# A change to a kernel

A Trainium2 kernel in raw Bass. Each change is traced through the code before it is run; then its result is given, and at the end why.

## The inputs

From the reference program:

~~~python
kernel_name = 'mk_xattn_ffn_d1_seqx_r2_6e24f9'
~~~

The reference program's inputs, by name, type and shape:

~~~text
x: float32 [16, 512, 1024]
ctx_512: float32 [16, 512, 256]
L0_xattn_Wc: float32 [1024, 1024]
L0_xattn_bc: float32 [1024]
L0_ffn_gate_kernel: float32 [1024, 32]
L0_ffn_gate_proj: float32 [32, 1024, 384]
L0_ffn_up_proj: float32 [32, 1024, 384]
L0_ffn_down_proj: float32 [32, 384, 1024]
~~~

## The kernel

This version passes the check below. Parts that the changes do not touch are left out, as marked.

~~~python
import concourse.bass as bass
from concourse import mybir
from contextlib import ExitStack
F32 = mybir.dt.float32
F32R = mybir.dt.float32r
BF16 = mybir.dt.bfloat16
I32 = mybir.dt.int32
U32 = mybir.dt.uint32
ALU = mybir.AluOpType
ACT = mybir.ActivationFunctionType
AX = mybir.AxisListType
P = 128
EPS = 1e-5
TOP_K = 8
HEAD_DIM = 64
GROUP_HEADS = 4
SLOT_ROWS = 512
SHORT, HALF_TILE = 384, 256
DMA_RING = 8192
def wait(eng, sem, value):
    if isinstance(value, int) and value <= 0:
        return
    eng.wait_ge(sem, value)
class Chain:
    def __init__(self, eng, sem, before):
        self.eng, self.sem, self.before, self.n = eng, sem, before, 0
    def then(self, instruction):
        instruction.then_inc(self.sem, 1)
        self.n += 1
        self.eng.wait_ge(self.sem, self.before + self.n)
def moe_block(nc, x, ctx_in, Wc, bc, gate_w, gate_proj, up_proj, down_proj, out):
    B, S, D = x.shape
    CD = ctx_in.shape[2]
    E, _, M = gate_proj.shape
    T = B * S
    DC = D // P
    MC = M // P
    TC = ctx_in.shape[1] // P
    SC = S // P
    H = D // HEAD_DIM
    G = H // GROUP_HEADS
    HALF = 512
    NH = D // HALF
    TILES = T // P
    PAD_ROW = T
    TABLE_PAD = E * T
# ... lines 47 to 52 stand in the diff
    x_rows = x.rearrange("b s d -> (b s) d")
    ctx_v = ctx_in.rearrange("b (c p) d -> p b c d", p=P)
    down_v = down_proj.rearrange("e (c p) d -> e p c d", p=P)
    xn_dram = nc.dram_tensor("xn_rows", (T + SLOT_ROWS, D), F32, kind="Internal").ap()
    table = nc.dram_tensor("slot_table", (TABLE_ROWS, 2), I32, kind="Internal").ap()
    sched_dram = nc.dram_tensor("tile_schedule", (SCHED, 4), I32, kind="Internal").ap()
    top = ExitStack()
    with top:
        def sb(ctx, name, shape, dt):
            return ctx.enter_context(nc.sbuf_tensor(name, shape, dt))
        def sem(name):
            return top.enter_context(nc.semaphore(name))
        banks = [top.enter_context(nc.psum_tensor(f"bank{n}", [P, 512], F32)) for n in range(8)]
        ident = sb(top, "ident", [P, P], F32)
        slot_base = sb(top, "slot_base", [P, E], F32)
        expert_base = sb(top, "expert_base", [P, E], F32)
        attention_mem = ExitStack()
        with attention_mem:
            WcT_hi = sb(attention_mem, "WcT_hi", [P, DC, D], F32R)
            WcT_lo = sb(attention_mem, "WcT_lo", [P, DC, D], F32R)
# ... lines 73 to 79 left out
            setup_stage(nc, sb, sem, banks, Wc, bc, gate_w, xn_dram, table, out, ident, ident_r, before_bf,
                        ones_bf, gate_sb, bias_row, iota_e, token_id, slot_base, expert_base, WcT_hi, WcT_lo,
                        D=D, DC=DC, E=E, T=T, TABLE_ROWS=TABLE_ROWS)
# ... lines 83 to 110 left out
            NEWTON_STEPS = 3
# ... lines 112 to 127 left out
            S_BANK, PT_BANK, O_BANK, MISC = banks[0:2], banks[2:4], banks[4:6], banks[6:8]
# ... lines 129 to 174 left out
            def all_tiles(eng, tile):
                for s in range(SC):
                    tile(Tile(0, s))
                with eng.Fori(1, B - 1) as b:
                    for s in range(SC):
                        tile(Tile(b, s))
                for s in range(SC):
                    tile(Tile(B - 1, s))
# ... lines 183 to 191 left out
            def _(sp):
                def store(j):
# ... lines 194 to 196 left out
                    sp.dma_start(xn_dram[bass.ds(j * P, P), :], xn2[:, :]).then_inc(xn2_stored, 16)
# ... lines 198 to 204 left out
                def tile(t):
                    load_x(t)
                    if t.back2:
                        store(t.i - 2)
                    if t.s == 2 and not (isinstance(t.b, int) and t.b == B - 1):
                        load_ctx(t.b + 1)
# ... lines 211 to 217 left out
            def _(pool):
                def hold(semaphore, value):
                    if isinstance(value, int) and value <= 0:
                        return
                    pool.wait_ge(semaphore, value)
                    pool.sem_inc(fence["pool"], 1)
                def factors(f, mv, scale, chain, before, signal):
# ... lines 225 to 234 left out
                    for n in range(NEWTON_STEPS):
                        last = n == NEWTON_STEPS - 1
# ... lines 237 to 245 left out
                def queries_lo(i, s):
# ... lines 247 to 249 left out
                    pool.tensor_tensor(x_t[s][:, :], x_t[s][:, :], bias_row[:, :], ALU.add).then_inc(xbias_ready, 1)
# ... lines 251 to 254 left out
                def scatter(j):
                    hold(entry_ready, j + 1)
                    for k in range(TOP_K):
                        pool.indirect_dma_start(
                            out=table, out_offset=bass.IndirectOffsetOnAxis(ap=slot_i[:, k:k + 1], axis=0),
                            in_=entry[:, k, :], in_offset=None, bounds_check=TABLE_ROWS - 1, oob_is_err=True,
                        ).then_inc(table_written, 16)
                def tile(t):
                    if t.next:
                        factors1(t.i + 1)
                        queries_lo(t.i + 1, t.next_s)
                    if t.back1:
                        factors2(t.i - 1)
                    if t.back2:
                        scatter(t.i - 2)
# ... lines 270 to 275 left out
                pool.wait_ge(table_written, 16 * TOP_K * TILES)
            @block.scalar
            def _(act):
# ... lines 279 to 288 left out
                def copy_queries(i, s, n):
                    act.wait_ge(qt_done, 4 * i + n + 1)
                    act.activation(qT[s % 2][:, 4 * n:4 * n + 4, :], MISC[n % 2][:, :].rearrange("p (h t) -> p h t", h=4),
                                   ACT.Copy).then_inc(qt_copied, 1)
# ... lines 293 to 297 left out
                def copy_keys(b, g):
                    act.wait_ge(kt_done, G * b + g + 1)
                    act.activation(kT[:, g, :], O_BANK[g % 2][:, :], ACT.Copy).then_inc(kt_copied, 1)
# ... lines 301 to 309 left out
                def copy_probs_hi(i, h):
# ... lines 311 to 314 left out
                    act.activation(pT_hi[g % 2][:, :, k, :], PT_BANK[h % 2][:, :].rearrange("p (c t) -> p c t", c=TC),
                                   ACT.Copy).then_inc(pthi_copied, 1)
                def copy_out_low(i, g):
                    act.wait_ge(pv_done, G * i + g + 1)
                    wait(act, osum_ready, 2 * (G * i + g))
                    act.activation(o_low[:, :], O_BANK[g % 2][HEAD_DIM:P, :], ACT.Copy).then_inc(olow_copied, 1)
                def split_out_hi(i, g):
# ... lines 322 to 324 left out
                    act.activation(oT_hi[:, 2 * g:2 * g + 2, :], o_sum[:, :, :], ACT.Copy).then_inc(othi_ready, 1)
# ... lines 326 to 331 left out
                def copy_xn2(j, n):
# ... lines 333 to 335 left out
                    act.activation(xn2T[:, 4 * n:4 * n + 4, :], MISC[n][:, :].rearrange("p (c t) -> p c t", c=4),
                                   ACT.Copy).then_inc(xt2_copied, 1)
# ... lines 338 to 342 left out
                def tile(t):
                    i = t.i
                    for h in range(H):
                        if h + 1 in ACT_HEADS:
                            normalise_probs(i, h + 1)
                        copy_probs_hi(i, h)
                        if h + AHEAD < H:
                            exponent(i, h + AHEAD)
                        elif t.next:
                            exponent(i + 1, h + AHEAD - H)
                        if h in OUT_SUM and (t.back1 or not OUT_SUM[h][0]):
                            copy_out_low(i - OUT_SUM[h][0], OUT_SUM[h][1])
                        if h in OUT_SPLIT and (t.back1 or not OUT_SPLIT[h][0]):
                            split_out_hi(i - OUT_SPLIT[h][0], OUT_SPLIT[h][1])
                        for b, g, is_values in values_and_keys_at(t, h):
                            if is_values:
                                values_hi(b, g)
                            else:
                                copy_keys(b, g)
                        if h == CHOOSE[0] and t.back2:
                            top_exponent(i - 2)
                        if h == NEXT_NORM and t.next:
                            normalise1(i + 1, t.next_s)
                        if h == NEXT_SPLIT and t.next:
                            queries_hi(i + 1)
                        if h in NEXT_QUERIES and t.next:
                            copy_queries(i + 1, t.next_s, NEXT_QUERIES.index(h))
                        if h == NORM2 and t.back1:
                            normalise2(i - 1)
                        if h in TRANSPOSE2 and t.back1:
                            copy_xn2(i - 1, TRANSPOSE2.index(h))
# ... lines 374 to 393 left out
            def _(dve):
# ... lines 395 to 432 left out
                def sum_out(i, g):
                    dve.wait_ge(olow_copied, G * i + g + 1)
                    wait(dve, otlo_ready, G * i + g)
                    for r in range(2):
                        hi, low = (o.rearrange("p (a two t) -> p a two t", two=2, t=P)[:, :, r, :]
                                   for o in (O_BANK[g % 2][0:HEAD_DIM, :], o_low[:, :]))
                        dve.tensor_tensor(o_sum[HEAD_DIM * r:HEAD_DIM * (r + 1), :, :], hi, low, ALU.add).then_inc(osum_ready, 1)
# ... lines 440 to 443 left out
                def residual(j, n, s):
                    cols = slice(n * HALF, (n + 1) * HALF)
# ... lines 446 to 450 left out
                    dve.tensor_tensor(x2[:, cols], MISC[n][:, :], x_t[s][:, cols], ALU.add).then_inc(x2_ready, 1)
# ... lines 452 to 476 left out
                def place(j):
# ... lines 478 to 484 left out
                    wait(dve, table_written, 16 * TOP_K * j)
# ... lines 486 to 564 left out
            def _(pe):
                def transpose_queries(i, n):
# ... lines 567 to 573 left out
                    for k in range(4):
                        last = nc.tensor.transpose(MISC[n % 2][:, k * P:(k + 1) * P].bitcast(F32R),
                                                   xq[:, 4 * n + k, :, :].rearrange("p two d -> p (two d)"), ident_r[:, :])
                    last.then_inc(qt_done, 1)
                def transpose_keys(b, g):
                    pe.wait_ge(vlo_ready, G * b + g + 1)
                    wait(pe, osum_ready, 2 * (G * (SC * b - 1) + g + 1))
                    for c in range(TC):
                        last = nc.tensor.transpose(O_BANK[g % 2][:, c * P:(c + 1) * P].bitcast(F32R),
                                                   v[:, c, g, :, :].rearrange("p two d -> p (two d)"), ident_r[:, :])
                    last.then_inc(kt_done, 1)
# ... lines 585 to 595 left out
                def transpose_probs(i, h):
                    if h in ACT_HEADS:
                        pe.wait_ge(probs_ready_act, len(ACT_HEADS) * i + ACT_HEADS.index(h) + 1)
# ... lines 599 to 602 left out
                    for c in range(TC):
                        last = nc.tensor.transpose(PT_BANK[h % 2][:, c * P:(c + 1) * P], probs[h % 4][:, c * P:(c + 1) * P],
                                                   ident[:, :])
                    last.then_inc(pt_done, 1)
                def values(b, s, i, g, cs):
# ... lines 608 to 618 left out
                    for c in cs:
                        for p in (pT_hi, pT_lo):
                            last = nc.tensor.matmul(O_BANK[g % 2][:, :], v[:, c, g, :, :].rearrange("p two d -> p (two d)"),
                                                    p[g % 2][:, c, :, :].rearrange("p h t -> p (h t)"),
                                                    start=(c == 0 and p is pT_hi), stop=(c == TC - 1 and p is pT_lo))
                    if cs[-1] == TC - 1:
                        last.then_inc(pv_done, 1)
                def project(j, n, cs):
# ... lines 627 to 630 left out
                    for c in cs:
                        if c % 2 == 0:
                            pe.wait_ge(otlo_ready, G * j + c // 2 + 1)
                        for o, w in ((oT_hi, WcT_hi), (oT_hi, WcT_lo), (oT_lo, WcT_hi)):
                            last = nc.tensor.matmul(MISC[n][:, :], o[:, c, :], w[:, c, n * HALF:(n + 1) * HALF],
                                                    start=(c == 0 and w is WcT_hi and o is oT_hi),
                                                    stop=(c == DC - 1 and o is oT_lo))
                    if cs[-1] == DC - 1:
                        last.then_inc(wo_done, 1)
                def transpose_xn2(j, n):
# ... lines 641 to 643 left out
                    for k in range(4):
                        c = 4 * n + k
                        last = nc.tensor.transpose(MISC[n][:, k * P:(k + 1) * P], xn2[:, c * P:(c + 1) * P], ident[:, :])
                    last.then_inc(xt2_done, 1)
                def router(j):
                    pe.wait_ge(xt2_copied, 2 * j + 2)
                    for c in range(DC):
                        last = nc.tensor.matmul(MISC[0][:, 0:E], xn2T[:, c, :], gate_sb[:, c, :], start=(c == 0), stop=(c == DC - 1))
                    last.then_inc(router_done, 1)
# ... lines 653 to 657 left out
                def tile(t):
                    i = t.i
                    for h in range(H):
                        if h + AHEAD < H:
                            scores(t.b, t.s, i, h + AHEAD)
                        elif t.next:
                            scores(t.next_b, t.next_s, i + 1, h + AHEAD - H)
                        transpose_probs(i, h)
                        if h >= 4:
                            values(t.b, t.s, i, h // 4 - 1, (h % 4,))
                        elif t.back1:
                            last_b, last_s = (t.b, t.s - 1) if t.s else (t.b - 1, SC - 1)
                            values(last_b, last_s, i - 1, G - 1, (h,))
                        for b, g, is_values in values_and_keys_at(t, h):
                            if not is_values:
                                transpose_keys(b, g)
                        if h == RANKS and t.back2:
                            ranks(i - 2)
                        if t.back1:
                            for n, c0, c1 in PROJECT.get(h, ()):
                                project(i - 1, n, list(range(c0, c1)))
                        if h in NEXT_QUERIES and t.next:
                            transpose_queries(i + 1, NEXT_QUERIES.index(h))
                        if h in TRANSPOSE2 and t.back1:
                            transpose_xn2(i - 1, TRANSPOSE2.index(h))
                        if h == ROUTER and t.back1:
                            router(i - 1)
# ... lines 685 to 690 left out
                all_tiles(pe, tile)
                ranks(TILES - 2)
                values(B - 1, SC - 1, TILES - 1, G - 1, range(TC))
                for n in range(NH):
                    project(TILES - 1, n, list(range(DC)))
                for n in range(2):
                    transpose_xn2(TILES - 1, n)
# ... lines 698 to 708 stand in the diff
    assert ROWS * P == TABLE_ROWS and T % SLOT_ROWS == 0
    mem = ExitStack()
    with mem:
        Wc_sb = sb(mem, "Wc_sb", [P, DC, D], F32)
        row_i = sb(mem, "row_i", [P, ROWS], I32)
        row_m = sb(mem, "row_m", [P, ROWS], I32)
        empty = sb(mem, "empty", [P, ROWS, 2], I32)
        zeros = sb(mem, "zeros", [P, D], F32)
# ... lines 717 to 721 left out
        GROUPS = [(c, n) for c in range(DC) for n in range(DC // 4)]
        @block.sync
        def _(sp):
            sp.dma_start(Wc_sb[:, :, :], Wc.rearrange("(n p) c -> p n c", p=P)).then_inc(wc_loaded, 16)
            sp.dma_start(gate_sb[:, :, :], gate_w.rearrange("(c p) e -> p c e", p=P)).then_inc(small_loaded, 16)
            sp.dma_start(bias_row[:, :], bc.unsqueeze(0).to_broadcast([P, D])).then_inc(small_loaded, 16)
            sp.wait_ge(empty_made, 2)
            sp.dma_start(table.rearrange("(p r) two -> p (r two)", p=P), empty[:, :, :].rearrange("p r two -> p (r two)")
# ... lines 730 to 734 left out
            sp.wait_ge(stored, 16 * (1 + 2 * SLOT_ROWS // P))
        @block.gpsimd
        def _(pool):
# ... lines 738 to 749 left out
            pool.iota(row_i[:, :], [[1, ROWS]], base=0, channel_multiplier=ROWS % SLOT_ROWS).then_inc(made, 1)
# ... lines 751 to 753 left out
        def _(dve):
# ... lines 755 to 759 left out
            dve.tensor_single_scalar(row_m[:, :], row_i[:, :], SLOT_ROWS - 1, ALU.bitwise_and).then_inc(ident_r_made, 1)
            dve.wait_ge(ident_r_made, 2)
            dve.tensor_scalar(empty[:, :, 0], row_m[:, :], float(T), None, ALU.add).then_inc(empty_made, 1)
            for k, (c, n) in enumerate(GROUPS):
                dve.wait_ge(wct_hi, k + 1)
                dve.tensor_tensor(WcT_lo[:, c, n * 512:(n + 1) * 512], banks[k % 2][:, :],
                                  WcT_hi[:, c, n * 512:(n + 1) * 512].bitcast(F32), ALU.subtract).then_inc(wct_lo, 1)
        @block.scalar
        def _(act):
            for k, (c, n) in enumerate(GROUPS):
                act.wait_ge(wct_done, k + 1)
                act.activation(WcT_hi[:, c, n * 512:(n + 1) * 512], banks[k % 2][:, :], ACT.Copy).then_inc(wct_hi, 1)
        @block.tensor
        def _(pe):
            pe.wait_ge(ident_made, 1)
            pe.wait_ge(wc_loaded, 16)
            for k, (c, n) in enumerate(GROUPS):
                if k >= 2:
                    pe.wait_ge(wct_lo, k - 1)
                for m in range(4):
# ... lines 780 to 786 stand in the diff
        steps = sb(mem, "steps", [P, SIZES], F32)
        upto = sb(mem, "upto", [P, E, E], F32)
        tile_no = sb(mem, "tile_no", [P, 2, SCHED_COLS], F32)
        count = sb(mem, "count", [P, E], F32)
# ... lines 791 to 793 left out
        ends = sb(mem, "ends", [P, E], F32)
        passed = sb(mem, "passed", [P, 2 * SCHED_COLS, E], F32)
        expert = sb(mem, "expert", [P, 2, SCHED_COLS], F32)
        taken = sb(mem, "taken", [P, SCHED_COLS, E], F32)
        first = sb(mem, "first", [P, SCHED_COLS], F32)
        offset = sb(mem, "offset", [P, SCHED_COLS], F32)
        offset2 = sb(mem, "offset2", [P, SCHED_COLS], F32)
        clamped = sb(mem, "clamped", [P, 2, SCHED_COLS], F32)
        expert_no = sb(mem, "expert_no", [P, E], F32)
        own = sb(mem, "own", [P, SCHED_COLS, E], F32)
        own_count = sb(mem, "own_count", [P, SCHED_COLS, E], F32)
        rows = sb(mem, "rows", [P, SCHED_COLS], F32)
        left = sb(mem, "left", [P, SCHED_COLS], F32)
# ... lines 807 to 812 left out
        def _(pool):
            pool.iota(steps[:, :], [[SLOT_ROWS, SIZES]], base=0, channel_multiplier=0,
                      allow_small_or_imprecise_dtypes=True).then_inc(consts, 1)
            pool.iota(tile_no[:, :, :], [[-1, 2], [P, SCHED_COLS]], base=0, channel_multiplier=1,
# ... lines 817 to 824 left out
        def _(dve):
            chain = Chain(dve, chain_sem, 0)
            do = chain.then
            do(dve.tensor_tensor(count[:, :], slot_base[:, :], expert_base[:, :], ALU.subtract))
            dve.wait_ge(consts, 5)
            do(dve.tensor_tensor(more[:, :, :], count[:, :].unsqueeze(2).to_broadcast([P, E, SIZES]),
                                 steps[:, :].unsqueeze(1).to_broadcast([P, E, SIZES]), ALU.is_gt))
# ... lines 832 to 838 stand in the diff
            do(dve.tensor_reduce(expert[:, :, :].rearrange("p a c -> p (a c)"), passed[:, :, :], AX.X, ALU.add))
            do(dve.tensor_tensor(taken[:, :, :], passed[:, 0:SCHED_COLS, :],
                                 tiles[:, :].unsqueeze(1).to_broadcast([P, SCHED_COLS, E]), ALU.mult))
            do(dve.tensor_reduce(first[:, :], taken[:, :, :], AX.X, ALU.add))
            do(dve.tensor_tensor(offset[:, :], tile_no[:, 0, :], first[:, :], ALU.subtract))
            do(dve.tensor_scalar(offset2[:, :], offset[:, :], float(SLOT_ROWS), None, ALU.mult))
            do(dve.scalar_tensor_tensor(out=offset[:, :], in0=expert[:, 0, :], scalar=float(T), in1=offset2[:, :],
                                        op0=ALU.mult, op1=ALU.add))
            do(dve.tensor_tensor(own[:, :, :], expert[:, 0, :].unsqueeze(2).to_broadcast([P, SCHED_COLS, E]),
                                 expert_no[:, :].unsqueeze(1).to_broadcast([P, SCHED_COLS, E]), ALU.is_equal))
            do(dve.tensor_tensor(own_count[:, :, :], own[:, :, :],
                                 count[:, :].unsqueeze(1).to_broadcast([P, SCHED_COLS, E]), ALU.mult))
            do(dve.tensor_reduce(rows[:, :], own_count[:, :, :], AX.X, ALU.add))
            do(dve.tensor_tensor(left[:, :], rows[:, :], offset2[:, :], ALU.subtract))
            do(dve.tensor_scalar(fits_short[:, :], left[:, :], float(SHORT), None, ALU.is_le))
            do(dve.tensor_scalar(fits_half[:, :], left[:, :], float(HALF_TILE), None, ALU.is_le))
            do(dve.tensor_tensor(sched[:, :, 3], fits_short[:, :], fits_half[:, :], ALU.add))
            do(dve.tensor_scalar(sched[:, :, 0], offset[:, :], float(TABLE_PAD), None, ALU.min))
            do(dve.tensor_scalar(clamped[:, :, :], expert[:, :, :], float(E - 1), None, ALU.min))
            do(dve.tensor_copy(sched[:, :, 1], clamped[:, 0, :]))
            do(dve.tensor_tensor(sched[:, :, 2], clamped[:, 0, :], clamped[:, 1, :], ALU.not_equal))
            dve.sem_inc(ready, 1)
        @block.sync
        def _(sp):
            sp.wait_ge(ready, 1)
            sp.dma_start(sched_dram.rearrange("(c p) k -> p c k", p=P), sched[:, :, :]).then_inc(stored, 16)
# ... lines 865 to 872 stand in the diff
    QUAD = 32
    KQ = P // QUAD
    RUNS = SLOT_ROWS // QUAD
    QUARTER_ROW = D // KQ
    assert QUARTER_ROW == DC * QUAD
    quarter_rows = xn_dram.rearrange("t (k d) -> (t k) d", k=KQ)
    weights_v = [w.rearrange("e (k c r) m -> e k r c m", k=KQ, r=QUAD) for w in (gate_proj, up_proj)]
    mem = ExitStack()
    with mem:
        gu_raw = sb(mem, "gu_raw", [P, 2, DC, M], F32)
        d_raw = sb(mem, "d_raw", [P, MC, D], F32)
        gu_hi = sb(mem, "gu_hi", [P, DC, 2, M], F32R)
        gu_lo = sb(mem, "gu_lo", [P, DC, 2, M], F32R)
        d_hi = sb(mem, "d_hi", [P, MC, D], F32R)
        d_lo = sb(mem, "d_lo", [P, MC, D], F32R)
        xg = sb(mem, "xg", [P, RUNS, QUARTER_ROW], F32)
        xT = sb(mem, "xT", [P, DC, SLOT_ROWS], F32)
        xT_hi = sb(mem, "xT_hi", [P, DC, SLOT_ROWS], F32R)
        xT_lo = sb(mem, "xT_lo", [P, DC, SLOT_ROWS], F32R)
        gated = [sb(mem, f"gated{n}", [P, SLOT_ROWS], F32) for n in range(2)]
        h = sb(mem, "h", [P, SLOT_ROWS], F32)
        h_hi = sb(mem, "h_hi", [P, MC, SLOT_ROWS], F32R)
        h_lo = sb(mem, "h_lo", [P, MC, SLOT_ROWS], F32R)
        rows_out = sb(mem, "rows_out", [P, Q, D], F32)
        entry_in = sb(mem, "entry_in", [P, RUNS, 2], I32)
        entry_next = sb(mem, "entry_next", [P, RUNS, 2], I32)
# ... lines 899 to 905 stand in the diff
        quarter_made, rows_made, entry_taken, entry_kept = sem("quarter_made"), sem("rows_made"), sem("entry_taken"), sem("entry_kept")
        xt_ready, xt_hi, xt_lo = sem("xt_ready"), sem("xt_hi"), sem("xt_lo")
        guhi_ready, gulo_ready, dhi_ready, dlo_ready = sem("guhi_ready"), sem("gulo_ready"), sem("dhi_ready"), sem("dlo_ready")
# ... lines 909 to 918 stand in the diff
        @block.sync
        def _(sp):
            def hold(semaphore, value):
                sp.wait_ge(semaphore, value)
                sp.sem_inc(fence["sp"], 1)
            def load_entries(t):
                first_row = sp.value_load(sched_row[0:1, bass.ds(4 * t, 1)], min_val=0, max_val=TABLE_PAD)
                wait(sp, entry_taken, t)
                for k in range(KQ):
# ... lines 928 to 954 stand in the diff
                if isinstance(value, int) and value <= 0:
                    return
                pool.wait_ge(semaphore, value)
                pool.sem_inc(fence["pool"], 1)
            def gather(t):
                hold(entry_loaded, 16 * KQ * (t + 1))
                pool.tensor_scalar(gather_row[:, :], entry_in[:, :, 0], float(KQ), quarter_no[:, :], ALU.mult, ALU.add
                                   ).then_inc(rows_made, 1)
                hold(rows_made, t + 1)
                hold(xt_ready, DC * t)
                for m in range(RUNS):
                    pool.indirect_dma_start(
                        out=xg[:, m, :], out_offset=None, in_=quarter_rows,
                        in_offset=bass.IndirectOffsetOnAxis(ap=gather_row[:, m:m + 1], axis=0),
                        bounds_check=KQ * (T + SLOT_ROWS) - 1, oob_is_err=True).then_inc(gathered, 16)
# ... lines 970 to 984 stand in the diff
                    pool.indirect_dma_start(
# ... lines 986 to 993 stand in the diff
            gather(0)
# ... lines 995 to 1002 stand in the diff
                act.wait_ge(xt_ready, DC * t + c + 1)
                wait(act, gu_done, MC * t)
                act.activation(xT_hi[:, c, :], xT[:, c, :], ACT.Copy).then_inc(xt_hi, 1)
            def gate_up_hi(t, j):
                cols = slice(j * P, (j + 1) * P)
                act.wait_ge(gu_loaded, 16 * 2 * KQ * (t + 1))
                wait(act, gu_done, MC * (t - 1) + j + 1)
                act.activation(gu_hi[:, :, :, cols], gu_raw[:, :, :, cols].rearrange("p n c m -> p c n m"), ACT.Copy
                               ).then_inc(guhi_ready, 1)
            def down_hi(t, k):
                act.wait_ge(d_loaded, 16 * (t + 1))
                wait(act, down_done, OUT_GROUPS * t)
                act.activation(d_hi[:, k, :], d_raw[:, k, :], ACT.Copy).then_inc(dhi_ready, 1)
            def silu(t, j):
                act.wait_ge(gu_done, MC * t + j + 1)
                wait(act, h_ready, MC * t + j - (1 if j else 2 - MC % 2))
                act.activation(gated[j % 2][:, :], GU_BANK[2 * j][:, :], ACT.Silu).then_inc(silu_ready, 1)
            def left_rows(t, q):
                act.wait_ge(down_done, OUT_GROUPS * t + NH * q + 1)
# ... lines 1022 to 1047 stand in the diff
                if c == 0:
                    dve.wait_ge(gathered, 16 * RUNS * (t + 1))
                    wait(dve, xt_lo, DC * t)
                dve.transpose(xT[:, c, :].rearrange("p (m r) -> p m r", r=QUAD), xg[:, :, c * QUAD:(c + 1) * QUAD]
                              ).then_inc(xt_ready, 1)
            def x_lo(t, c):
                dve.wait_ge(xt_hi, DC * t + c + 1)
                dve.tensor_tensor(xT_lo[:, c, :], xT[:, c, :], xT_hi[:, c, :].bitcast(F32), ALU.subtract
                                  ).then_inc(xt_lo, 1)
            def gate_up_lo(t, j):
                cols = slice(j * P, (j + 1) * P)
                dve.wait_ge(guhi_ready, MC * t + j + 1)
                dve.tensor_tensor(gu_lo[:, :, :, cols], gu_raw[:, :, :, cols].rearrange("p n c m -> p c n m"),
                                  gu_hi[:, :, :, cols].bitcast(F32), ALU.subtract).then_inc(gulo_ready, 1)
            def down_lo(t, k):
                dve.wait_ge(dhi_ready, MC * t + k + 1)
                dve.tensor_tensor(d_lo[:, k, :], d_raw[:, k, :], d_hi[:, k, :].bitcast(F32), ALU.subtract
                                  ).then_inc(dlo_ready, 1)
            def hidden(t, j):
                dve.wait_ge(silu_ready, MC * t + j + 1)
                wait(dve, hlo_ready, MC * t + j)
                dve.tensor_tensor(h[:, :], GU_BANK[2 * j + 1][:, :], gated[j % 2][:, :], ALU.mult).then_inc(h_ready, 1)
                dve.wait_ge(h_ready, MC * t + j + 1)
                wait(dve, down_done, OUT_GROUPS * t)
                dve.tensor_copy(h_hi[:, j, :], h[:, :]).then_inc(hhi_ready, 1)
                dve.wait_ge(hhi_ready, MC * t + j + 1)
                dve.tensor_tensor(h_lo[:, j, :], h[:, :], h_hi[:, j, :].bitcast(F32), ALU.subtract).then_inc(hlo_ready, 1)
            def right_rows(t, q):
                dve.wait_ge(down_done, OUT_GROUPS * t + NH * q + 2)
# ... lines 1077 to 1110 stand in the diff
                            pe.wait_ge(xt_lo, DC * t + c + 1)
                        for w, v in ((gu_hi, xT_hi), (gu_hi, xT_lo), (gu_lo, xT_hi)):
                            last = nc.tensor.matmul(bank[:, 0:cols], w[:, c, n, j * P:(j + 1) * P], v[:, c, 0:cols],
# ... lines 1114 to 1129 stand in the diff
                if ks[-1] == MC - 1:
                    last.then_inc(down_done, 1)
            def products(t, cols):
                for j in range(MC):
                    gate_up(t, j, cols)
                early, late = list(range(MC - 1)), [MC - 1]
# ... lines 1136 to 1138 left out
                down(t, 1, late)
                for g in range(2, OUT_GROUPS):
                    if g // NH * P < cols:
                        down(t, g, early + late)
                    else:
# ... lines 1144 to 1151 stand in the diff
                with pe.If(size > 1):
                    products(t, HALF_TILE)
                with pe.Else():
                    with pe.If(size > 0):
# ... lines 1156 to 1162 stand in the diff
    import numpy as _np
    import concourse.bacc as _bacc
    from concourse import mybir as _mybir
    from concourse.bass_utils import run_bass_kernel_spmd as _run
    nc = _bacc.Bacc("TRN2", target_bir_lowering=False, num_devices=1, dynamic_dma_scratch_size=DMA_RING)
# ... lines 1168 to 1172 left out
    B, S, D = inputs["x"].shape
    out = nc.dram_tensor("out_rows", (B * S + SLOT_ROWS, D), F32, kind="ExternalOutput").ap()
    moe_block(nc, *args, out)
    r = _run(nc, [arrays], core_ids=[0])
    return r.results[0]["out_rows"][:B * S].reshape(B, S, D)
~~~

## The check

Each version is built for the chip and then run in the instruction-level simulator with its race detector on. The run must end, and the outputs must be finite and agree with the reference within bounds. A version can fail by a data race, a semaphore race, a deadlock, NaN or inf, wrong values, a read of memory that it has not written, or a refusal by the build. The simulator fills memory that was never written with NaN and refuses most reads of bytes that still belong to an earlier tile.

## Change 1, to the kernel above

~~~diff
--- before.py
+++ after.py
@@ -47,6 +47,7 @@
     TABLE_ROWS = TABLE_PAD + SLOT_ROWS
     QUARTERS = SLOT_ROWS // P
     MOST_TILES = (T * TOP_K + E * (SLOT_ROWS - 1)) // SLOT_ROWS
+    LEAST_TILES = (T * TOP_K + SLOT_ROWS - 1) // SLOT_ROWS
     SCHED_COLS = (MOST_TILES + 2 + P - 1) // P
     SCHED = SCHED_COLS * P
     assert CD == G * HEAD_DIM and TC * P == 512 and S == 512 and QUARTERS == 4
@@ -698,11 +699,11 @@
                 router(TILES - 1)
                 ranks(TILES - 1)
         sched_row = sb(top, "sched_row", [1, SCHED * 4], I32)
-        tiles_used = sb(top, "tiles_used", [P, 1], I32)
-        schedule_stage(nc, sb, sem, slot_base, expert_base, sched_dram, sched_row, tiles_used, T=T, E=E,
-                       SCHED_COLS=SCHED_COLS, TABLE_PAD=TABLE_PAD)
-        experts_stage(nc, sb, sem, banks, sched_row, tiles_used, xn_dram, table, gate_proj, up_proj, down_v, out,
-                      T=T, D=D, DC=DC, M=M, MC=MC, E=E, TABLE_PAD=TABLE_PAD, MOST_TILES=MOST_TILES)
+        tiles_over = sb(top, "tiles_over", [P, 1], I32)
+        schedule_stage(nc, sb, sem, slot_base, expert_base, sched_dram, sched_row, tiles_over, T=T, E=E,
+                       SCHED_COLS=SCHED_COLS, TABLE_PAD=TABLE_PAD, LEAST_TILES=LEAST_TILES)
+        experts_stage(nc, sb, sem, banks, sched_row, tiles_over, xn_dram, table, gate_proj, up_proj, down_v, out,
+                      T=T, D=D, DC=DC, M=M, MC=MC, E=E, TABLE_PAD=TABLE_PAD, MOST_TILES=MOST_TILES, LEAST_TILES=LEAST_TILES)
 def setup_stage(nc, sb, sem, banks, Wc, bc, gate_w, xn_dram, table, out, ident, ident_r, before_bf, ones_bf, gate_sb,
                 bias_row, iota_e, token_id, slot_base, expert_base, WcT_hi, WcT_lo, *, D, DC, E, T, TABLE_ROWS):
     ROWS = TABLE_ROWS // P
@@ -780,7 +781,8 @@
                     last = nc.tensor.transpose(banks[k % 2][:, m * P:(m + 1) * P], Wc_sb[:, 4 * n + m, c * P:(c + 1) * P],
                                                ident[:, :])
                 last.then_inc(wct_done, 1)
-def schedule_stage(nc, sb, sem, slot_base, expert_base, sched_dram, sched_row, tiles_used, *, T, E, SCHED_COLS, TABLE_PAD):
+def schedule_stage(nc, sb, sem, slot_base, expert_base, sched_dram, sched_row, tiles_over, *, T, E, SCHED_COLS, TABLE_PAD,
+                   LEAST_TILES):
     SIZES = T // SLOT_ROWS
     mem = ExitStack()
     with mem:
@@ -832,7 +834,7 @@
             do(dve.tensor_reduce(tiles[:, :], more[:, :, :], AX.X, ALU.add))
             do(dve.tensor_tensor(part[:, :, :], upto[:, :, :], tiles[:, :].unsqueeze(1).to_broadcast([P, E, E]), ALU.mult))
             do(dve.tensor_reduce(ends[:, :], part[:, :, :], AX.X, ALU.add))
-            do(dve.tensor_copy(tiles_used[:, :], ends[:, E - 1:E]))
+            do(dve.tensor_scalar(tiles_over[:, :], ends[:, E - 1:E], -float(LEAST_TILES), None, ALU.add))
             do(dve.tensor_tensor(passed[:, :, :],
                                  tile_no[:, :, :].rearrange("p a c -> p (a c)").unsqueeze(2).to_broadcast([P, 2 * SCHED_COLS, E]),
                                  ends[:, :].unsqueeze(1).to_broadcast([P, 2 * SCHED_COLS, E]), ALU.is_ge))
@@ -865,8 +867,8 @@
             sp.wait_ge(stored, 16)
             sp.dma_start(sched_row[:, :], sched_dram.rearrange("t k -> (t k)").unsqueeze(0)).then_inc(stored, 16)
             sp.wait_ge(stored, 32)
-def experts_stage(nc, sb, sem, banks, sched_row, tiles_used, xn_dram, table, gate_proj, up_proj, down_v, out, *,
-                  T, D, DC, M, MC, E, TABLE_PAD, MOST_TILES):
+def experts_stage(nc, sb, sem, banks, sched_row, tiles_over, xn_dram, table, gate_proj, up_proj, down_v, out, *,
+                  T, D, DC, M, MC, E, TABLE_PAD, MOST_TILES, LEAST_TILES):
     Q = SLOT_ROWS // P
     NH = D // 512
     OUT_GROUPS = Q * NH
@@ -899,7 +901,8 @@
         entry_now = sb(mem, "entry_now", [P, Q, 2], I32)
         quarter_no = sb(mem, "quarter_no", [P, 1], F32)
         gather_row = sb(mem, "gather_row", [P, RUNS], I32)
-        GU_BANK, D_BANK = banks[0:6], banks[6:8]
+        GU_BANK = banks[0:6]
+        D_BANK = (banks[6:8], banks[0:2], banks[2:4], banks[6:8])
         ROWS_AFTER = (0, 2, 5)
         gu_loaded, d_loaded, entry_loaded = sem("gu_loaded"), sem("d_loaded"), sem("entry_loaded")
         gathered, scattered = sem("gathered"), sem("scattered")
@@ -909,10 +912,10 @@
         gu_done, silu_ready, h_ready, hhi_ready, hlo_ready = sem("gu_done"), sem("silu_ready"), sem("h_ready"), sem("hhi_ready"), sem("hlo_ready")
         down_done, left_ready, right_ready = sem("down_done"), sem("left_ready"), sem("right_ready")
         fence = {n: sem(f"fence2_{n}") for n in ("pool", "sp")}
-        def all_tiles(eng, tile):
-            used = eng.value_load(tiles_used[0:1, 0:1], min_val=1, max_val=MOST_TILES)
-            tile(0)
-            with eng.Fori(1, MOST_TILES) as t:
+        def used_tiles(eng):
+            return eng.value_load(tiles_over[0:1, 0:1], min_val=0, max_val=MOST_TILES - LEAST_TILES) + LEAST_TILES
+        def tiles_from(eng, first, used, tile):
+            with eng.Fori(first, MOST_TILES) as t:
                 with eng.If(t < used):
                     tile(t)
         block = mem.enter_context(nc.Block())
@@ -928,27 +931,38 @@
                     sp.dma_start(entry_in[k * QUAD:(k + 1) * QUAD, :, :].rearrange("r (q m) two -> r q (m two)", q=Q),
                                  table[bass.ds(first_row, SLOT_ROWS), :].rearrange("(q r m) two -> r q (m two)", q=Q, r=QUAD)
                                  ).then_inc(entry_loaded, 16)
-            def load_weights(t):
+            def expert_of(t):
                 e = sp.value_load(sched_row[0:1, bass.ds(4 * t + 1, 1)], min_val=0, max_val=E - 1)
                 first = isinstance(t, int) and t == 0
                 only = {} if first else {"cond": sp.value_load(sched_row[0:1, bass.ds(4 * t + 2, 1)], min_val=0, max_val=1)}
+                return e, only
+            def load_gate_up(t):
+                e, only = expert_of(t)
                 wait(sp, gulo_ready, MC * t)
                 for n, w in enumerate(weights_v):
                     for k in range(KQ):
                         sp.dma_start(gu_raw[k * QUAD:(k + 1) * QUAD, n, :, :],
                                      w[bass.ds(e, 1), k, :, :, :].rearrange("e r c m -> r (e c) m"), **only
                                      ).then_inc(gu_loaded, 16)
+            def load_down(t):
+                e, only = expert_of(t)
                 wait(sp, dlo_ready, MC * t)
                 sp.dma_start(d_raw[:, :, :], down_v[bass.ds(e, 1), :, :, :].rearrange("e p c d -> p (e c) d"), **only
                              ).then_inc(d_loaded, 16)
             def tile(t):
-                load_entries(t + 2)
-                load_weights(t + 1)
-                hold(d_loaded, 16 * (t + 2))
+                load_gate_up(t - 1)
+                load_entries(t)
+                load_down(t - 1)
+                hold(d_loaded, 16 * t)
+            used = used_tiles(sp)
             load_entries(0)
-            load_weights(0)
+            load_gate_up(0)
+            load_down(0)
             load_entries(1)
-            all_tiles(sp, tile)
+            tiles_from(sp, 2, used, tile)
+            load_gate_up(used - 1)
+            load_down(used - 1)
+            hold(d_loaded, 16 * used)
         @block.gpsimd
         def _(pool):
             def hold(semaphore, value):
@@ -970,15 +984,15 @@
             def keep(t):
                 pool.tensor_copy(entry_next[:, :, :], entry_in[:, :, :]).then_inc(entry_taken, 1)
                 hold(entry_taken, t + 1)
-            def tile(t):
+            def take(t):
+                hold(scattered, 16 * Q * t)
                 for k in range(KQ):
                     quad = slice(k * QUAD, (k + 1) * QUAD)
                     pool.tensor_copy(entry_now[quad, :, :],
                                      entry_next[quad, :, :].rearrange("r (q k) two -> r q k two", k=KQ)[:, :, k, :]
                                      ).then_inc(entry_kept, 1)
                 hold(entry_kept, KQ * (t + 1))
-                keep(t + 1)
-                gather(t + 2)
+            def scatter(t):
                 for q in range(Q):
                     hold(left_ready, Q * t + q + 1)
                     hold(right_ready, Q * t + q + 1)
@@ -986,8 +1000,13 @@
                         out=out, out_offset=bass.IndirectOffsetOnAxis(ap=entry_now[:, q, 0:1], axis=0),
                         in_=rows_out[:, q, :], in_offset=None, bounds_check=T + SLOT_ROWS - 1, oob_is_err=True,
                         compute_op=ALU.add).then_inc(scattered, 16)
-                hold(gathered, 16 * RUNS * (t + 3))
-                hold(scattered, 16 * Q * (t + 1))
+            def tile(t):
+                take(t - 2)
+                keep(t - 1)
+                hold(gathered, 16 * RUNS * t)
+                gather(t)
+                scatter(t - 2)
+            used = used_tiles(pool)
             for k in range(KQ):
                 pool.memset(quarter_no[k * QUAD:(k + 1) * QUAD, :], float(k)).then_inc(quarter_made, 1)
             pool.wait_ge(quarter_made, KQ)
@@ -995,8 +1014,15 @@
             keep(0)
             hold(gathered, 16 * RUNS)
             gather(1)
-            hold(gathered, 16 * RUNS * 2)
-            all_tiles(pool, tile)
+            tile(2)
+            tiles_from(pool, 3, used, tile)
+            take(used - 2)
+            keep(used - 1)
+            scatter(used - 2)
+            take(used - 1)
+            scatter(used - 1)
+            hold(gathered, 16 * RUNS * used)
+            hold(scattered, 16 * Q * used)
         @block.scalar
         def _(act):
             def x_hi(t, c):
@@ -1022,26 +1048,36 @@
                 if q == 0:
                     act.wait_ge(entry_kept, KQ * (t + 1))
                     wait(act, scattered, 16 * Q * t)
-                act.activation(rows_out[:, q, 0:512], D_BANK[0][:, :], ACT.Copy,
+                act.activation(rows_out[:, q, 0:512], D_BANK[q][0][:, :], ACT.Copy,
                                scale=entry_now[:, q, 1:2].bitcast(F32)).then_inc(left_ready, 1)
             def tile(t):
                 for k in range(MC):
-                    down_hi(t, k)
-                    silu(t, k)
-                left_rows(t, 0)
-                gate_up_hi(t + 1, 0)
+                    down_hi(t - 1, k)
+                silu(t - 1, 0)
+                silu(t - 1, 1)
+                gate_up_hi(t, 0)
+                gate_up_hi(t, 1)
+                silu(t - 1, 2)
+                left_rows(t - 1, 0)
+                gate_up_hi(t, 2)
                 for c in range(DC):
-                    x_hi(t + 1, c)
+                    x_hi(t, c)
                     if c in ROWS_AFTER:
-                        left_rows(t, 1 + ROWS_AFTER.index(c))
-                for j in range(1, MC):
-                    gate_up_hi(t + 1, j)
+                        left_rows(t - 1, 1 + ROWS_AFTER.index(c))
+            used = used_tiles(act)
             gate_up_hi(0, 0)
             for c in range(DC):
                 x_hi(0, c)
             for j in range(1, MC):
                 gate_up_hi(0, j)
-            all_tiles(act, tile)
+            tile(1)
+            tiles_from(act, 2, used, tile)
+            for k in range(MC):
+                down_hi(used - 1, k)
+            for j in range(MC):
+                silu(used - 1, j)
+            for q in range(Q):
+                left_rows(used - 1, q)
         @block.vector
         def _(dve):
             def transpose_rows(t, c):
@@ -1077,34 +1113,49 @@
                 if q == 0:
                     dve.wait_ge(entry_kept, KQ * (t + 1))
                     wait(dve, scattered, 16 * Q * t)
-                dve.tensor_scalar(rows_out[:, q, 512:1024], D_BANK[1][:, :], entry_now[:, q, 1:2].bitcast(F32), None,
+                dve.tensor_scalar(rows_out[:, q, 512:1024], D_BANK[q][1][:, :], entry_now[:, q, 1:2].bitcast(F32), None,
                                   ALU.mult).then_inc(right_ready, 1)
             def tile(t):
                 for k in range(MC):
-                    down_lo(t, k)
-                    hidden(t, k)
-                    for c in ((0, 1, 2, 3), (4, 5, 6, 7), ())[k]:
-                        transpose_rows(t + 1, c)
-                right_rows(t, 0)
-                gate_up_lo(t + 1, 0)
+                    down_lo(t - 1, k)
+                hidden(t - 1, 0)
+                for c in range(DC // 2):
+                    transpose_rows(t, c)
+                hidden(t - 1, 1)
+                for c in range(DC // 2, DC):
+                    transpose_rows(t, c)
+                gate_up_lo(t, 0)
+                gate_up_lo(t, 1)
+                hidden(t - 1, 2)
+                right_rows(t - 1, 0)
+                gate_up_lo(t, 2)
                 for c in range(DC):
-                    x_lo(t + 1, c)
+                    x_lo(t, c)
                     if c in ROWS_AFTER:
-                        right_rows(t, 1 + ROWS_AFTER.index(c))
-                for j in range(1, MC):
-                    gate_up_lo(t + 1, j)
+                        right_rows(t - 1, 1 + ROWS_AFTER.index(c))
+            used = used_tiles(dve)
             gate_up_lo(0, 0)
             for c in range(DC):
                 transpose_rows(0, c)
                 x_lo(0, c)
             for j in range(1, MC):
                 gate_up_lo(0, j)
-            all_tiles(dve, tile)
+            tile(1)
+            tiles_from(dve, 2, used, tile)
+            for k in range(MC):
+                down_lo(used - 1, k)
+            for j in range(MC):
+                hidden(used - 1, j)
+            for q in range(Q):
+                right_rows(used - 1, q)
         @block.tensor
         def _(pe):
             def gate_up(t, j, cols):
                 pe.wait_ge(gulo_ready, MC * t + j + 1)
                 wait(pe, h_ready, MC * (t - 1) + j + 1)
+                if j < 2:
+                    wait(pe, left_ready, Q * (t - 1) + j + 2)
+                    wait(pe, right_ready, Q * (t - 1) + j + 2)
                 for n, bank in enumerate(GU_BANK[2 * j:2 * j + 2]):
                     for c in range(DC):
                         if j == 0 and n == 0:
@@ -1114,16 +1165,21 @@
                                                     start=(c == 0 and w is gu_hi and v is xT_hi),
                                                     stop=(c == DC - 1 and w is gu_lo))
                 last.then_inc(gu_done, 1)
+            def bank_free(t, q, n):
+                if q == 0:
+                    wait(pe, (left_ready, right_ready)[n], Q * t)
+                elif q == Q - 1:
+                    pe.wait_ge((left_ready, right_ready)[n], Q * t + 1)
             def down(t, g, ks, cols=512):
                 q, n = divmod(g, NH)
                 if ks[0] == 0:
-                    wait(pe, (left_ready, right_ready)[n], Q * t + q)
+                    bank_free(t, q, n)
                 for k in ks:
                     if g == 0:
                         pe.wait_ge(dlo_ready, MC * t + k + 1)
                         pe.wait_ge(hlo_ready, MC * t + k + 1)
                     for v, w in ((h_hi, d_hi), (h_hi, d_lo), (h_lo, d_hi)):
-                        last = nc.tensor.matmul(D_BANK[n][:, 0:cols], v[:, k, q * P:(q + 1) * P],
+                        last = nc.tensor.matmul(D_BANK[q][n][:, 0:cols], v[:, k, q * P:(q + 1) * P],
                                                 w[:, k, n * 512:n * 512 + cols],
                                                 start=(k == ks[0] == 0 and v is h_hi and w is d_hi),
                                                 stop=(k == MC - 1 and v is h_lo))
@@ -1144,8 +1200,8 @@
                         empty_group(t, g)
             def empty_group(t, g):
                 q, n = divmod(g, NH)
-                wait(pe, (left_ready, right_ready)[n], Q * t + q)
-                nc.tensor.matmul(D_BANK[n][:, 0:P], h_hi[:, 0, 0:P], d_hi[:, 0, 0:P], start=True, stop=True
+                bank_free(t, q, n)
+                nc.tensor.matmul(D_BANK[q][n][:, 0:P], h_hi[:, 0, 0:P], d_hi[:, 0, 0:P], start=True, stop=True
                                  ).then_inc(down_done, 1)
             def tile(t):
                 size = pe.value_load(sched_row[0:1, bass.ds(4 * t + 3, 1)], min_val=0, max_val=2)
@@ -1156,7 +1212,10 @@
                         products(t, SHORT)
                     with pe.Else():
                         products(t, SLOT_ROWS)
-            all_tiles(pe, tile)
+            used = used_tiles(pe)
+            tile(0)
+            tile(1)
+            tiles_from(pe, 2, used, tile)
 _INS = ["x", "ctx_512", "L0_xattn_Wc", "L0_xattn_bc", "L0_ffn_gate_kernel", "L0_ffn_gate_proj", "L0_ffn_up_proj",
         "L0_ffn_down_proj"]
 def kernel(**inputs):
~~~

### Trace

1. The diff hunk by hunk.
- `LEAST_TILES` is a new constant.
- `tiles_used` becomes `tiles_over` [P,1] I32, the same size, written by `tensor_scalar(ends[:, E-1:E], -LEAST_TILES, add)`.
- `D_BANK` becomes a table over q: q0 banks 6,7; q1 banks 0,1; q2 banks 2,3; q3 banks 6,7. `GU_BANK` stays banks 0-5.
- `used_tiles` loads a register and adds the constant. `tiles_from` starts at a given tile, and epilogues use `used - 1` and `used - 2`.
- SP: the weight load is split. `tile(t)` does gate/up of t-1, entries of t, down of t-1, and holds `d_loaded` at 16t.
- Pool: `take`, `keep`, `gather` and `scatter` are reordered. ACT and DVE are shifted one tile.
- PE: `gate_up` gains waits on `left_ready` and `right_ready`, and `bank_free` replaces the old D-bank wait.

2. `LEAST_TILES`. The slot counts add up to T*8, and each expert takes ceil(count/512) tiles, so the total is at least ceil(8T/512). S is 512 and `all_tiles` peels batches 0 and B-1, so T is at least 1024 and LEAST is at least 16. `tiles_over` is therefore never negative. The unconditional `tile(1)` and pool's `tile(2)` are always real tiles. The fp32 sum of small integers is exact, and the int32 SBUF output is legal for VectorE. `used` reaches at most MOST_TILES, so `4 * (used - 1) + 2` stays inside `sched_row`.

3. PSUM, down into GU banks. MC is 3. Can down q1 write banks 0,1 while `silu(t,0)` or `hidden(t,0)` still reads them? Group 0 waits `hlo_ready` up to 3t+3. The printed loop for g>=2 follows `down(t, 1, late)`, so the wait for k=2 has been met. `hidden(t,2)` follows `hidden(t,0)` and `(t,1)` with their own completion waits, and each waits `silu_ready`. All GU reads of tile t are finished. Empty groups lie in the same loop and are covered.

4. The reverse direction. `gate_up(t,0)` writes banks 0,1, last read by rows q1 of t-1, and its wait is `left_ready` and `right_ready` >= 4(t-1)+2, exactly q0 and q1. For j=1 the wait is 4(t-1)+3, covering q2 on banks 2,3. Values for t=0 are -2 and -1, skipped; for t=1 they are 2 and 3; for t=7 they are 26 and 27. j=2 uses banks 4,5, which down never touches, and `h_ready` 3(t-1)+3 covers them.

5. Banks 6,7. q0 waits for 4t rows (q3 of t-1 read), and q3 waits for 4t+1 (q0 of t read). ScalarE reads index 0 and VectorE index 1, matching `(left_ready, right_ready)[n]`. No same-bank pair is left unordered.

6. Do partial tiles read unwritten PSUM? With 256 columns, q2 is empty: 128 columns of bank 2 are written and all 512 are read. The Trainium skill's PSUM page says `first_mm` clears bits, not data, so the rest is old data. Bank 2 was filled 512 wide as a PT bank in attention. Those rows are pads whose weight entry is zero in the setup's `empty` table as far as printed, and the stale numbers are finite. Unused columns of `h_hi` are not read by a down group, since only q*128 < cols is multiplied. The next `gate_up` begins with `start=True`.

7. `silu(t,0)` waits `h_ready` >= 3t-1, although gated[0] was last read by `hidden(t-1,2)`, count 3t. Is that a race? It also waits `gu_done` 3t+1; PE issues that matmul after `down(t-1,0)` waited `hlo_ready` 3t, which follows count 3t of `h_ready`. The other wait closes it.

8. Pool, first trips: gather(0), keep(0), hold gathered 256, gather(1), then tile(2): take(0), keep(1), hold gathered 512, gather(2), scatter(0). `gather_row` is rewritten only after earlier gathers have landed. `xg` waits `xt_ready` 8t. `entry_next` is rewritten by keep(t-1) after take(t-2) held `entry_kept` 4(t-1). `entry_now` is rewritten only after `scattered` 64(t-2), which implies that all row readers and offset reads of the older tile are done. Scatters of successive tiles are kept apart by the same hold. Last trips: tile(used-1) did keep(used-2); the epilogue does take(used-2), keep(used-1), scatter(used-2), take(used-1), scatter(used-1). No index is skipped or repeated.

9. SP. `load_entries(t)` waits `entry_taken` t, which keep(t-1) supplies after gather(t-1) consumed `entry_in`. `load_gate_up(t-1)` waits `gulo_ready` 3(t-1) and `load_down(t-1)` waits `dlo_ready` 3(t-1), so the raw buffers are free. Can increments of two loads mix? load_down(1) is issued after dlo 3, which required `d_loaded` 16 and the conversions; later ones follow the hold as well. The gate/up and entry loads are likewise issued only after the earlier load was consumed. The epilogue supplies gate/up and down of used-1, for totals of used each.

10. Deadlock, a middle tile. ACT tile(t) starts with `down_hi(t-1)`, needing `d_loaded` 16t, which SP tile(t) gives. That needs keep(t-1) in pool tile(t), hence take(t-2), hence scatter(t-3) in pool tile(t-1), whose rows come from ACT and DVE tile(t-2): earlier. `gate_up_hi(t,0)` needs load_gate_up(t) in SP tile(t+1), which waits `gulo_ready` 3t from DVE tile(t-1): earlier. `left_rows(t-1,0)` needs take(t-1) in pool tile(t+1), behind gather(t) (transposes of t-1) and scatter(t-2) (rows in tile(t-1)): earlier. Its matmul needs `hidden(t-1,2)`, which needs `silu(t-1,2)`, placed ahead of it.

11. PE against this order. PE `down(t-1,q3)` needs rows (t-1,0), which come before `gate_up_hi(t,2)` and x. Of PE, `x_hi(t,0)` needs only `gu_done` 3t. `gate_up(t,0)` needs rows (t-1,1), issued after `x_hi(t,0)`, which does not wait for it. PE `gate_up(t,0)` wants x chunks 0..7; ACT releases them interleaved with rows (t-1,1..3), whose down groups PE issued before. No cycle is found.

12. DVE. `transpose_rows(t,0)` waits gathered 256(t+1), given by pool tile(t), and `xt_lo` 8t, from its own earlier work. It sits between hidden 0 and 1, which does not feed gather(t). `hidden(t-1,0)` waits `down_done` 8(t-1), meaning PE t-2 is finished; that needs `down_lo` and `hidden` of t-2 and rows (t-2,0), all from tile(t-1). `gate_up_lo(t,0..1)` ahead of `hidden(t-1,2)` matches ACT, which does `gate_up_hi(t,0..1)` ahead of `silu(t-1,2)`.

13. Start and end. ACT and DVE tile(1) use weights 1 (SP tile(2)) and gather(1). PE runs tiles 0 and 1 and then the loop from 2. ACT and DVE epilogues do down, silu or hidden, and four rows for used-1; `silu` j=2 waits `h_ready` 3(used-1)+1, which DVE gives after j=0. The totals are 4·used rows and scatters of 64·used.

14. The Pool queue carries at most 16 gathers with four scatters alive, plus the final four after the gathers have been consumed. Whether more live registers fit in the build (`used` across loops, two `expert_of` loads) cannot be read here.

15. The riskiest new access is down q1/q2 and `gate_up` j<2 sharing banks 0-3. It is closed by the `hlo_ready` wait of group 0 and by `Q * (t - 1) + j + 2` on both row semaphores. No fault was found, so the forecast is a pass, with the remaining doubt on the unseen lines and on the builder's register use.

Verdict before the run: it passes the check (chance of passing: 86 in 100).

### Result

The version failed with a data race.

~~~text
RaceCondition: Serialization hazard (Pool instruction with Q7 core 2 reading SBUF partitions 32-47 then Pool instruction with Q7 core 0 reading SBUF partitions 32-47): the earlier instruction completes at semaphore $174 >= 512 and engine Pool has only waited for $174 >= 256 when the current instruction issues; two Q7 cores both reading, or both writing, the same 16 SBUF partitions at the same time can corrupt data and hang the Pool engine (seen on trn2 hardware). Make the Pool engine wait for the earlier instruction's completion before it issues the current one.
Earlier instruction:
I-11455 :  PL DMACopy out=[dt.float32@xg_set+3840:[[4096, 128], [1, 256]]] in=[dt.float32@xn_rows_set:[[256, 34816], [1, 256]], dt.int32@gather_row_set+15:[[16, 128], [1, 1]], R[Pool_val_34815_11453]] queue=qPoolDynamic mode=Copy oob_is_err=True cce_op=AluOpType.bypass single_packet=False ant_dge_precooked=False  update:S[gathered]+=16
Current instruction:
I-11457 :  PL TensorCopy out=[dt.int32@entry_now_set+256:[[8, 32], [1, 8]]] in=[dt.int32@entry_next_set+1026:[[32, 32], [8, 4], [1, 2]]]  update:S[entry_kept]++1
~~~

## Trying a fix

The earlier instruction is the last copy of `gather(1)`: `gather_row` column 15, complete when `gathered` reaches 512. Pool has waited only for 256, before `gather(1)`. Its next work is `take(0)` in `tile(2)`, and the current instruction is that function's k=1 copy, on partitions 32-63. Its core 0 reads 32-47, which core 2 reads for the 128-partition gather. The change placed `take(t - 2)` ahead of `hold(gathered, 16 * RUNS * t)`; the old order waited for all gathers before the quadrant copies. The loop has the same order, `take` ahead of the `gathered` hold, though from `take(1)` on a `scattered` hold precedes the copies. In the epilogue `take(used - 2)` follows `gather(used - 1)`, whose hold for `16 * RUNS * used` comes last. The fix puts both holds ahead of the `take`. `keep` starts at partition 0, so its cores match the gather's.

~~~diff
--- before.py
+++ after.py
@@ -1002,7 +1002,7 @@
                         compute_op=ALU.add).then_inc(scattered, 16)
             def tile(t):
+                hold(gathered, 16 * RUNS * t)
                 take(t - 2)
                 keep(t - 1)
-                hold(gathered, 16 * RUNS * t)
                 gather(t)
                 scatter(t - 2)
@@ -1017,4 +1017,5 @@
             tile(2)
             tiles_from(pool, 3, used, tile)
+            hold(gathered, 16 * RUNS * used)
             take(used - 2)
             keep(used - 1)
@@ -1022,5 +1023,4 @@
             take(used - 1)
             scatter(used - 1)
-            hold(gathered, 16 * RUNS * used)
             hold(scattered, 16 * Q * used)
         @block.scalar
~~~

Every `take` now follows completion of all gathers issued so far: 512 before `take(0)`, `256 * t` in the loop, `256 * used` in the epilogue. The last `take` has no gather behind it, and its `scattered` hold covers the scatters. The moved waits concern copies already issued, which need no later Pool work, so no cycle arises. No total changes. The remaining risk is a fault elsewhere in the shifted schedule, which the early stop hid. Chance of passing: 86 in 100.

The patched version passed the check.

The run confirms the order with both holds ahead of the `take` calls; it was not run on a chip, and neither hunk was tested alone. It cures the fault. It gives up the overlap of `take(0)` and `keep(1)` with gathers in flight. The cause says the gathered hold of the epilogue "comes last"; `hold(scattered, 16 * Q * used)` still followed it.

## Why change 1 failed

The deciding rule comes from the message: two Q7 cores both reading the same 16 SBUF partitions must be kept apart by a wait for the earlier instruction's completion, though neither writes them. Before the change `hold(gathered, 16 * RUNS * 2)` and, at each tile's end, `hold(gathered, 16 * RUNS * (t + 3))` gave it. A chip could be harmed too: the message says that the hazard was seen on trn2 hardware.

The trace in hindsight. Step 8 went wrong. It wrote out the fatal order, "take(0), keep(1), hold gathered 512", then tested overwriting, landing, the scatters and the tile indices, but never which core serves which partitions. It left out that Pool instructions sharing no written byte may still need a wait between them.

The printed code showed the danger. `take` copies from `quad = slice(k * QUAD, (k + 1) * QUAD)`, starting also at 32, 64 and 96, while each gather reads its offsets on partitions from 0. No step listed the two removed holds on `gathered` as lost protection.

In the later trips the quadrant copies also stand behind a hold on `scattered`: in `tile(3)` of the failing version, `take(1)` waits for `scattered` 64, the count of `scatter(0)`, which Pool issued after `gather(2)`. That trip was not reached in the failing run. Step 15's "No fault was found" falls with step 8. The passing run bears out the forecast's remaining claim, that the PSUM sharing of steps 3 to 5 is ordered.

To carry over. When a change moves a Pool completion wait past compute on partition slices, compare the start partitions with those of every Pool instruction or Pool-issued indirect DMA still in flight. Require a completion wait where different cores both read, or both write, the same 16 partitions, even if they touch no byte in common.
